# A change to a kernel

A Trainium2 kernel in Tile for eight cores. Each change is traced through the code before it is run; then its result is given, and at the end why.

## The inputs

From the reference program:

~~~python
kernel_name = 'mk_prb_d2_jaxref_r8_2aea45'
~~~

The reference program's inputs, by name, type and shape, before any split over the cores:

~~~text
L0_attn_qkv: bfloat16 [8, 256, 256]
L0_attn_in_proj: bfloat16 [768, 256]
L0_attn_in_proj_bias: bfloat16 [768]
L0_attn_out_w: bfloat16 [256, 256]
L0_attn_out_b: bfloat16 [256]
L0_attn_alibi_slopes: bfloat16 [16]
L0_ffn_Wg: bfloat16 [8, 256, 256]
L0_ffn_Wu: bfloat16 [8, 256, 256]
L0_ffn_Wd: bfloat16 [8, 256, 256]
L0_ffn_Wr: bfloat16 [256, 8]
L0_ffn_temperature: bfloat16 [1]
L1_attn_Wq: bfloat16 [16, 256, 16]
L1_attn_bq: bfloat16 [16, 16]
L1_attn_Wk: bfloat16 [16, 256, 16]
L1_attn_bk: bfloat16 [16, 16]
L1_attn_Wv: bfloat16 [16, 256, 16]
L1_attn_bv: bfloat16 [16, 16]
L1_attn_Wo: bfloat16 [256, 256]
L1_attn_bo: bfloat16 [256]
L1_ffn_W1: bfloat16 [1024, 256]
L1_ffn_b1: bfloat16 [1024]
L1_ffn_W2: bfloat16 [256, 1024]
L1_ffn_b2: bfloat16 [256]
~~~

## The kernel

This version passes the check below.

~~~python
import math
import concourse.tile as tile
from concourse import mybir
from concourse.kernels.custom_comms.mesh import tile_mesh_allgather_device
F32 = mybir.dt.float32
BF = mybir.dt.bfloat16
OP = mybir.AluOpType
AF = mybir.ActivationFunctionType
AX = mybir.AxisListType
GROUPS = [list(range(8))]
ALL = ("core_a", "core_b", "hbm")
NEG = -30000.0
GC = 1.0 / math.e
GL = 0.5 - math.log(4.0 / 3.0)
GU = 0.5
def input_shard_spec():
    return {
        "L0_attn_qkv": (ALL, None, None),
        "L1_ffn_W1": (ALL, None),
        "L1_ffn_W2": (None, ALL),
    }
USE_MAX = False
def kernel(tc, ins, outs):
    nc = tc.nc
    out = outs[0]
    ins = {k: v[tuple(slice(None) for _ in v.shape)] for k, v in ins.items()}
    V, S, G, PE, SP = nc.vector, nc.scalar, nc.gpsimd, nc.tensor, nc.sync
    with (
        tc.sbuf_pool(name="const", bufs=1) as cp,
        tc.sbuf_pool(name="work", bufs=1) as wp,
        tc.sbuf_pool(name="roll", bufs=3) as rp,
        tc.psum_pool(name="ps_sc", bufs=3) as psc,
        tc.psum_pool(name="ps_mm", bufs=1) as pmm,
        tc.psum_pool(name="ps_acc", bufs=1) as pacc,
        nc.allow_low_precision(reason="bf16 operands"),
        nc.allow_non_contiguous_dma(reason="small strided loads"),
    ):
        def mm(shape, dt=F32, name="mmt"):
            return pmm.tile(shape, dt, tag="mm", name=name)
        def sc(name="sct"):
            return psc.tile([128, 2, 512], F32, tag="sc", name=name)
        NOSYNC = mybir.DependencyInfo(mybir.DependencyClass.NoSync, mybir.DependencyReason.DATA)
        last_in = {}
        def after(inst, prev):
            tc.add_manual_dep(inst.ins, prev.ins.name, NOSYNC, reason="order")
        def chain(key, inst):
            if key in last_in:
                after(inst, last_in[key])
            last_in[key] = inst
            return inst
        keep = []
        def mul(t, o, lhsT, rhs, start):
            keep.append(t)
            return chain(id(t), PE.matmul(o, lhsT, rhs, start=start, stop=True, skip_group_check=True))
        def tr(t, o, src, idn):
            keep.append(t)
            return chain(id(t), PE.transpose(o, src, idn))
        S.preload_act_table(AF.Exp)
        x = cp.tile([128, 2, 256], BF, name="x")
        SP.dma_start(out=x[:], in_=ins["L0_attn_qkv"][0].rearrange("(t p) d -> p t d", p=128))
        inp = cp.tile([128, 6, 256], BF, name="inp")
        S.dma_start(out=inp[:], in_=ins["L0_attn_in_proj"].rearrange("(t p) d -> p t d", p=128))
        aug0 = cp.tile([128, 1024], BF, name="aug0")
        aug1 = cp.tile([128, 1024], BF, name="aug1")
        rows = cp.tile([128, 1024], BF, name="rows")
        V.memset(aug0[:], 0.0)
        V.memset(rows[:], 0.0)
        G.memset(aug1[:], 0.0)
        bias = ins["L0_attn_in_proj_bias"]
        hv = lambda a: a.rearrange("o (h j) -> o h j", j=32)
        slp = cp.tile([1, 16], BF, name="slp")
        SP.dma_start(out=slp[:], in_=ins["L0_attn_alibi_slopes"].unsqueeze(0))
        SP.dma_start(out=hv(aug0[0:1, :])[:, :, 0:16], in_=bias[0:512].unsqueeze(0).rearrange("o (h j) -> o h j", j=16))
        SP.dma_start(out=rows[0:1, 0:256], in_=bias[512:768].unsqueeze(0))
        wr = cp.tile([128, 2, 8], BF, name="wr")
        SP.dma_start(out=wr[:], in_=ins["L0_ffn_Wr"].rearrange("(c p) e -> p c e", p=128))
        temp = cp.tile([128, 1], BF, name="temp")
        SP.dma_start(out=temp[:], in_=ins["L0_ffn_temperature"].unsqueeze(0).to_broadcast([128, 1]))
        outw = cp.tile([128, 2, 256], BF, name="outw")
        S.dma_start(out=outw[:], in_=ins["L0_attn_out_w"].rearrange("(t p) d -> p t d", p=128))
        w1s = cp.tile([128, 256], BF, name="w1s")
        w2s = cp.tile([128, 2, 128], BF, name="w2s")
        wg, wu, wd = [], [], []
        for e2 in range(4):
            for lst, nm in ((wg, "Wg"), (wu, "Wu"), (wd, "Wd")):
                t = cp.tile([128, 2, 2, 256], BF, name=f"{nm}{e2}")
                SP.dma_start(out=t[:], in_=ins["L0_ffn_" + nm][2 * e2:2 * e2 + 2].rearrange("e (c p) f -> p e c f", p=128))
                lst += [t[:, 0], t[:, 1]]
            if e2 == 0:
                SP.dma_start(out=w1s[:], in_=ins["L1_ffn_W1"][:, :])
                SP.dma_start(out=w2s[:], in_=ins["L1_ffn_W2"].rearrange("(c p) h -> p c h", p=128))
                SP.dma_start(out=rows[0:1, 256:512], in_=ins["L0_attn_out_b"].unsqueeze(0))
        ident = cp.tile([128, 128], BF, name="ident")
        identf = cp.tile([128, 128], F32, name="identf")
        mhalf = cp.tile([128, 2], F32, name="mhalf")
        V.memset(identf[:], 0.0)
        G.memset(mhalf[:], -0.5)
        G.affine_select(out=identf[:], in_=identf[:], compare_op=OP.not_equal, fill=1.0, base=0, pattern=[[-1, 128]], channel_multiplier=1)
        V.tensor_copy(out=ident[:], in_=identf[:])
        onesm = cp.tile([128, 128], BF, name="onesm")
        V.memset(onesm[:], 1.0)
        onesf = cp.tile([128, 128], F32, name="onesf")
        V.memset(onesf[:], 1.0)
        posf = cp.tile([1, 256], F32, name="posf")
        G.iota(posf[:], pattern=[[1, 256]], base=0, channel_multiplier=0, allow_small_or_imprecise_dtypes=True)
        augr = cp.tile([128, 256], BF, name="augr")
        V.memset(augr[:], 0.0)
        V.memset(augr[0:1, :], 1.0)
        V.tensor_copy(out=augr[32:33, :], in_=posf[:])
        maskn = cp.tile([128, 128], BF, name="maskn")
        V.memset(maskn[:], 0.0)
        G.affine_select(out=maskn[:], in_=maskn[:], compare_op=OP.is_ge, fill=NEG, base=0, pattern=[[-1, 128]], channel_multiplier=1)
        ar = lambda t, p, n, j: hv(t[p:p + 1, n:n + 512])[:, :, j]
        V.tensor_scalar(out=ar(aug0, 0, 0, 16), in0=slp[:], scalar1=4.0, scalar2=None, op0=OP.mult)
        V.memset(ar(aug0, 32, 0, 18), 4.0)
        V.memset(ar(aug0, 32, 512, 16), 1.0)
        V.memset(ar(aug0, 0, 512, 17), 1.0)
        V.tensor_scalar(out=ar(aug0, 0, 512, 18), in0=slp[:], scalar1=-1.0, scalar2=None, op0=OP.mult)
        def layernorm(src, hi, full=None):
            st = wp.tile([128, 2, 6], F32, name="lnst")
            mv = wp.tile([128, 2, 2], F32, name="lnmv")
            rs = wp.tile([128, 2], F32, name="lnrs")
            for t in range(2):
                V.bn_stats(out=st[:, t, :], in_=src[:, t, :])
                V.bn_aggr(out=mv[:, t, :], in_=st[:, t, :])
            V.tensor_scalar(out=rs[:], in0=mv[:, :, 1], scalar1=1e-5, scalar2=None, op0=OP.add)
            G.tensor_tensor(out=rs[:], in0=rs[:], in1=mhalf[:], op=OP.pow)
            for dst in (hi, full):
                if dst is not None:
                    for t in range(2):
                        V.tensor_scalar(out=dst[:, t, :], in0=src[:, t, :], scalar1=mv[:, t, 0:1], scalar2=rs[:, t:t + 1], op0=OP.subtract, op1=OP.mult)
        def transposed(src, nm):
            dst = wp.tile([128, 2, 256], BF, name=nm)
            ps = mm([128, 2, 256], BF)
            for c in range(2):
                for t in range(2):
                    tr(ps, ps[:, c, t * 128:(t + 1) * 128], src[:, t, c * 128:(c + 1) * 128], ident[:])
            V.tensor_copy(out=dst[:], in_=ps[:])
            return dst
        def project_bias(aug, vrow):
            tiles = []
            for k in range(2):
                ps = sc()
                for g in range(4):
                    mul(ps, ps[:, g // 2, (g % 2) * 256:(g % 2 + 1) * 256], aug[:, k * 512 + g * 128:k * 512 + (g + 1) * 128], augr[:], start=(g % 2 == 0))
                tiles.append(ps)
            pv = sc()
            for t in range(2):
                mul(pv, pv[:, t, 0:256], augr[:, 0:128], rows[:, vrow:vrow + 256], start=True)
            return tiles, pv
        def project(pre, wq, wk, wv, xnT):
            tiles, pv = pre
            res = []
            for k, (w, nm, s) in enumerate(((wq, "q", 0.25), (wk, "k", 1.0))):
                dst = wp.tile([128, 4, 256], BF, name=f"{nm}T")
                ps = tiles[k]
                for g in range(4):
                    for c in range(2):
                        mul(ps, ps[:, g // 2, (g % 2) * 256:(g % 2 + 1) * 256], w[:, c, g * 128:(g + 1) * 128], xnT[:, c, :], start=False)
                S.activation(out=dst[:, 0:2, :].rearrange("p g q -> p (g q)"), in_=ps[:, 0, :], func=AF.Copy, scale=s)
                V.tensor_scalar(out=dst[:, 2:4, :].rearrange("p g q -> p (g q)"), in0=ps[:, 1, :], scalar1=s, scalar2=None, op0=OP.mult)
                res.append(dst)
            vaug = wp.tile([128, 2, 16, 17], BF, name="vaug")
            G.memset(vaug[:, :, :, 16], 1.0)
            for t in range(2):
                for c in range(2):
                    mul(pv, pv[:, t, 0:256], xnT[:, c, t * 128:(t + 1) * 128], wv[:, c, :], start=False)
            S.activation(out=vaug[:, :, :, 0:16], in_=pv[:, :, 0:256].rearrange("p t (h j) -> p t h j", j=16), func=AF.Copy)
            return res[0], res[1], vaug
        def subtract_max(qT, kT):
            mpad = wp.tile([128, 2, 4, 4, 32], BF, name="mpad")
            G.memset(mpad[:], 0.0)
            for sp in range(2):
                ps = sc()
                for i in range(2):
                    mul(ps, ps[:, i, :], ident[:], maskn[:].unsqueeze(1).to_broadcast([128, 4, 128]), start=True)
                for g in range(4):
                    for i in range(2):
                        s = sp * 2 + i
                        mul(ps, ps[:, i, g * 128:(g + 1) * 128], qT[32 * s:32 * s + 32, g, 0:128], kT[32 * s:32 * s + 32, g, 0:128], start=False)
                V.tensor_reduce(out=mpad[:, 0, :, sp * 2:sp * 2 + 2, 17].rearrange("p g s -> p s g"), in_=ps[:].rearrange("p i (g k) -> p i g k", g=4), axis=AX.X, op=OP.max, negate=True)
            for sp in range(2):
                for gp in range(2):
                    ps = sc()
                    for i in range(2):
                        mul(ps, ps[:, i, :].rearrange("p (g k) -> p g k", g=2)[:, :, 128:256], ident[:], maskn[:].unsqueeze(1).to_broadcast([128, 2, 128]), start=True)
                    for gl in range(2):
                        for i in range(2):
                            s, g = sp * 2 + i, gp * 2 + gl
                            mul(ps, ps[:, i, gl * 256:(gl + 1) * 256], qT[32 * s:32 * s + 32, g, 128:256], kT[32 * s:32 * s + 32, g, :], start=False)
                    V.tensor_reduce(out=mpad[:, 1, gp * 2:gp * 2 + 2, sp * 2:sp * 2 + 2, 17].rearrange("p g s -> p s g"), in_=ps[:].rearrange("p i (g k) -> p i g k", g=2), axis=AX.X, op=OP.max, negate=True)
            mT = mm([128, 4, 256], BF)
            for qt in range(2):
                for g in range(4):
                    tr(mT, mT[:, g, qt * 128:(qt + 1) * 128], mpad[:, qt, g, :, :].rearrange("p s j -> p (s j)"), ident[:])
            V.tensor_tensor(out=qT[:], in0=qT[:], in1=mT[:], op=OP.add)
        def attention(qT, kT, vaug, floor, exp_after=None):
            P0 = wp.tile([128, 2, 2, 2, 2, 256], BF, name="P0")
            P1 = wp.tile([128, 2, 2, 4, 128], BF, name="P1")
            lastexp = None
            def ex(o, i):
                nonlocal lastexp
                lastexp = S.activation(out=o, in_=i, func=AF.Exp)
                if exp_after is not None:
                    after(lastexp, exp_after)
            for sp in range(2):
                ps = sc()
                for g in range(4):
                    for i in range(2):
                        s = sp * 2 + i
                        mul(ps, ps[:, i, g * 128:(g + 1) * 128], kT[32 * s:32 * s + 32, g, 128:256], qT[32 * s:32 * s + 32, g, 128:256], start=True)
                ex(P1[:, sp].rearrange("p i g q -> p i (g q)"), ps[:])
                d1 = P1[:, sp].rearrange("p i g q -> p (i g) q")
                G.affine_select(out=d1, in_=d1, compare_op=OP.is_ge, fill=0.0, base=0, pattern=[[0, 8], [1, 128]], channel_multiplier=-1)
                for gp in range(2):
                    ps = sc()
                    for gl in range(2):
                        for i in range(2):
                            s, g = sp * 2 + i, gp * 2 + gl
                            mul(ps, ps[:, i, gl * 256:(gl + 1) * 256], kT[32 * s:32 * s + 32, g, 0:128], qT[32 * s:32 * s + 32, g, :], start=True)
                    ex(P0[:, sp, gp].rearrange("p i g q -> p i (g q)"), ps[:])
                    dg = P0[:, sp, gp, :, :, 0:128].rearrange("p i g q -> p (i g) q")
                    G.affine_select(out=dg, in_=dg, compare_op=OP.is_ge, fill=0.0, base=0, pattern=[[0, 4], [1, 128]], channel_multiplier=-1)
                if floor:
                    for gp in range(2):
                        ps = sc()
                        for i in range(2):
                            mul(ps, ps[:, i, :], onesm[:], P0[:, sp, gp, i].rearrange("p g q -> p (g q)"), start=True)
                            mul(ps, ps[:, i, :].rearrange("p (g q) -> p g q", g=2)[:, :, 128:256], onesm[:], P1[:, sp, i, gp * 2:gp * 2 + 2, :], start=False)
                        p0 = P0[:, sp, gp].rearrange("p i g q -> p i (g q)")
                        V.scalar_tensor_tensor(out=p0, in0=ps[:], scalar=1e-10, in1=p0, op0=OP.mult, op1=OP.max)
                        for i in range(2):
                            p1 = P1[:, sp, i, gp * 2:gp * 2 + 2, :]
                            V.scalar_tensor_tensor(out=p1, in0=ps[:, i, :].rearrange("p (g q) -> p g q", g=2)[:, :, 128:256], scalar=1e-10, in1=p1, op0=OP.mult, op1=OP.max)
            att = wp.tile([128, 2, 256], BF, name="att")
            if floor:
                cs = wp.tile([128, 256], F32, name="cs")
                ps = mm([128, 256])
                mul(ps, ps[:].rearrange("p (h j) -> p h j", j=16), onesm[:], vaug[:, 1, :, 0:16], start=True)
                S.activation(out=cs[:], in_=ps[:], func=AF.Copy, scale=1e-10)
            pv = sc()
            pvv = pv[:, :, 0:272].rearrange("p t (h j) -> p t h j", j=17)
            for qt in range(2):
                for h in range(16):
                    g, s = divmod(h, 4)
                    sp, i = divmod(s, 2)
                    gp, gl = divmod(g, 2)
                    mul(pv, pvv[:, qt, h, :], P0[:, sp, gp, i, gl, qt * 128:(qt + 1) * 128], vaug[:, 0, h, :], start=True)
                    if qt == 1:
                        mul(pv, pvv[:, qt, h, :], P1[:, sp, i, g, :], vaug[:, 1, h, :], start=False)
            ri = wp.tile([128, 2, 16], F32, name="ri")
            V.reciprocal(out=ri[:], in_=pvv[:, :, :, 16])
            for qt in range(2):
                rb = ri[:, qt, :].unsqueeze(2).to_broadcast([128, 16, 16])
                if floor and qt == 0:
                    af = wp.tile([128, 16, 16], F32, name="af")
                    V.tensor_tensor(out=af[:], in0=pvv[:, qt, :, 0:16], in1=rb, op=OP.mult)
                    V.tensor_tensor(out=att[:, qt, :], in0=af[:].rearrange("p h j -> p (h j)"), in1=cs[:], op=OP.add)
                else:
                    V.tensor_tensor(out=att[:, qt, :].rearrange("p (h j) -> p h j", j=16), in0=pvv[:, qt, :, 0:16], in1=rb, op=OP.mult)
            return att, lastexp
        xh = wp.tile([128, 2, 256], BF, name="xh")
        xn = wp.tile([128, 2, 256], F32, name="xn0")
        layernorm(x, xh, xn)
        xnT = transposed(xh, "xnT0")
        pre0 = project_bias(aug0, 0)
        wq0 = cp.tile([128, 2, 512], BF, name="wq0")
        wk0 = cp.tile([128, 2, 512], BF, name="wk0")
        wv0 = cp.tile([128, 2, 256], BF, name="wv0")
        ow0 = cp.tile([128, 2, 256], BF, name="ow0")
        G.memset(wq0[:], 0.0)
        G.memset(wk0[:], 0.0)
        def flip(k, dst):
            ps = mm([128, 2, 256], BF)
            for c in range(2):
                for j in range(2):
                    src = outw[:, j, c * 128:(c + 1) * 128] if k == 3 else inp[:, 2 * k + j, c * 128:(c + 1) * 128]
                    tr(ps, ps[:, c, j * 128:(j + 1) * 128], src, ident[:])
            if k < 2:
                S.activation(out=dst[:].rearrange("p c (h j) -> p c h j", j=32)[:, :, :, 0:16], in_=ps[:].rearrange("p c (h j) -> p c h j", j=16), func=AF.Copy)
            else:
                S.activation(out=dst[:], in_=ps[:], func=AF.Copy)
        for k, dst in enumerate((wq0, wk0, wv0)):
            flip(k, dst)
        qT, kT, vaug = project(pre0, wq0, wk0, wv0, xnT)
        xl = wp.tile([128, 2, 256], BF, name="xl")
        V.tensor_tensor(out=xl[:], in0=xn[:], in1=xh[:], op=OP.subtract)
        xlT = transposed(xl, "xlT")
        lg = mm([128, 2, 8])
        for t in range(2):
            n = 0
            for src in (xnT, xlT):
                for c in range(2):
                    mul(lg, lg[:, t, :], src[:, c, t * 128:(t + 1) * 128], wr[:, c, :], start=(n == 0))
                    n += 1
        T8 = lambda nm, n=8: wp.tile([128, 2, n], F32, name=nm)
        sct = wp.tile([128, 1], F32, name="sctmp")
        V.reciprocal(out=sct[:], in_=temp[:])
        V.tensor_scalar(out=sct[:], in0=sct[:], scalar1=0.5, scalar2=None, op0=OP.mult)
        inh = T8("inh")
        S.activation(out=inh[:], in_=lg[:], func=AF.Tanh, scale=sct[:])
        V.tensor_scalar(out=inh[:], in0=inh[:], scalar1=0.5, scalar2=0.5, op0=OP.mult, op1=OP.add)
        zone, dist = T8("zone"), T8("dist")
        V.tensor_scalar(out=dist[:], in0=inh[:], scalar1=-GC, scalar2=None, op0=OP.add)
        V.scalar_tensor_tensor(out=dist[:], in0=dist[:], scalar=-1.0, in1=dist[:], op0=OP.mult, op1=OP.max)
        wz = T8("wz")
        S.activation(out=wz[:], in_=dist[:], func=AF.Exp, scale=-10.0)
        fbv = T8("fbv", 16)
        V.memset(fbv[:], -1.0)
        for j in range(6):
            V.memset(fbv[:, :, 8 + j], -2.0 - j)
        S.activation(out=fbv[:, :, 0:8], in_=dist[:], func=AF.Exp, scale=-1.0 / 0.3)
        V.tensor_scalar(out=zone[:], in0=inh[:], scalar1=float(GL), scalar2=None, op0=OP.is_ge)
        V.scalar_tensor_tensor(out=zone[:], in0=inh[:], scalar=float(GU), in1=zone[:], op0=OP.is_le, op1=OP.mult)
        V.tensor_tensor(out=wz[:], in0=wz[:], in1=zone[:], op=OP.mult)
        top = T8("top")
        fr = T8("fr", 16)
        for t in range(2):
            V.max(out=top[:, t, :], in_=fbv[:, t, 0:8])
        V.tensor_copy(out=top[:, :, 2:8], in_=fbv[:, :, 8:14])
        for t in range(2):
            V.match_replace(out=fr[:, t, :], in_to_replace=top[:, t, :], in_values=fbv[:, t, :], imm_value=-100.0)
        fw = T8("fw")
        V.scalar_tensor_tensor(out=fw[:], in0=fr[:, :, 0:8], scalar=-100.0, in1=fbv[:, :, 0:8], op0=OP.is_equal, op1=OP.mult)
        ws, fs, no = T8("ws", 1), T8("fs", 1), T8("no", 1)
        bc8 = lambda a: a[:].to_broadcast([128, 2, 8])
        V.tensor_reduce(out=ws[:], in_=wz[:], axis=AX.X, op=OP.add)
        V.tensor_reduce(out=fs[:], in_=fw[:], axis=AX.X, op=OP.add)
        V.tensor_scalar(out=fs[:], in0=fs[:], scalar1=1e-8, scalar2=None, op0=OP.max)
        V.reciprocal(out=fs[:], in_=fs[:])
        V.tensor_scalar(out=no[:], in0=ws[:], scalar1=1e-8, scalar2=None, op0=OP.is_lt)
        V.tensor_tensor(out=fw[:], in0=fw[:], in1=bc8(fs), op=OP.mult)
        V.tensor_tensor(out=fw[:], in0=fw[:], in1=wz[:], op=OP.subtract)
        V.tensor_tensor(out=fw[:], in0=fw[:], in1=bc8(no), op=OP.mult)
        V.tensor_tensor(out=wz[:], in0=wz[:], in1=fw[:], op=OP.add)
        V.tensor_reduce(out=ws[:], in_=wz[:], axis=AX.X, op=OP.add)
        V.tensor_scalar(out=ws[:], in0=ws[:], scalar1=1e-8, scalar2=None, op0=OP.max)
        V.reciprocal(out=ws[:], in_=ws[:])
        wgt = wp.tile([128, 2, 8], BF, name="wgt")
        V.tensor_tensor(out=wgt[:], in0=wz[:], in1=bc8(ws), op=OP.mult)
        wb = wp.tile([128, 8, 256], BF, name="wb")
        for ep in range(4):
            ps = mm([128, 2, 256])
            for i in range(2):
                for t in range(2):
                    mul(ps, ps[:, i, t * 128:(t + 1) * 128], wgt[:, t, 2 * ep + i:2 * ep + i + 1].to_broadcast([128, 128]), ident[:], start=True)
            S.activation(out=wb[:, 2 * ep:2 * ep + 2, :], in_=ps[:], func=AF.Copy)
        acc = pacc.tile([128, 2, 256], F32, name="acc")
        mul(acc, acc[:], augr[:, 0:128], rows[:, 256:512].unsqueeze(1).to_broadcast([128, 2, 256]), start=True)
        if USE_MAX:
            subtract_max(qT, kT)
        att, lexp = attention(qT, kT, vaug, True)
        flip(3, ow0)
        attT = transposed(att, "attT")
        for t in range(2):
            for c in range(2):
                mul(acc, acc[:, t, :], attT[:, c, t * 128:(t + 1) * 128], ow0[:, c, :], start=False)
        for e in range(8):
            xw = rp.tile([128, 2, 256], BF, name="xw")
            (G if e in (2, 4, 6) else V).tensor_tensor(out=xw[:], in0=xnT[:], in1=wb[:, e:e + 1, :].to_broadcast([128, 2, 256]), op=OP.mult)
            ps = sc()
            for k, (w, src) in enumerate(((wg[e], xnT), (wu[e], xw))):
                for f in range(2):
                    for c in range(2):
                        mul(ps, ps[:, k, f * 256:(f + 1) * 256], w[:, c, f * 128:(f + 1) * 128], src[:, c, :], start=(c == 0))
            sg_ = rp.tile([128, 512], BF, name="silu")
            lsilu = S.activation(out=sg_[:], in_=ps[:, 0, :], func=AF.Silu)
            after(lsilu, lexp)
            hT = rp.tile([128, 2, 256], BF, name="hT")
            V.tensor_tensor(out=hT[:].rearrange("p f q -> p (f q)"), in0=sg_[:], in1=ps[:, 1, :], op=OP.mult)
            for t in range(2):
                for f in range(2):
                    mul(acc, acc[:, t, :], hT[:, f, t * 128:(t + 1) * 128], wd[e][:, f, :], start=False)
        x1 = wp.tile([128, 2, 256], F32, name="x1")
        for t in range(2):
            V.tensor_tensor(out=x1[:, t, :], in0=x[:, t, :], in1=acc[:, t, :], op=OP.add)
        SP.dma_start(out=hv(aug1[0:1, 0:512])[:, :, 0:16], in_=ins["L1_attn_bq"].unsqueeze(0))
        SP.dma_start(out=hv(aug1[0:1, 512:1024])[:, :, 0:16], in_=ins["L1_attn_bk"].unsqueeze(0))
        SP.dma_start(out=rows[0:1, 512:768], in_=ins["L1_attn_bv"].rearrange("h j -> (h j)").unsqueeze(0))
        SP.dma_start(out=rows[0:1, 768:1024], in_=ins["L1_attn_bo"].unsqueeze(0))
        G.memset(ar(aug1, 0, 512, 17), 1.0)
        b1t = cp.tile([128, 8], BF, name="b1t")
        SP.dma_start(out=b1t[:], in_=ins["L1_ffn_b1"].rearrange("(t p) -> p t", p=128))
        b1f = cp.tile([128, 8], F32, name="b1f")
        G.tensor_copy(out=b1f[:], in_=b1t[:])
        b2t = cp.tile([128, 256], BF, name="b2t")
        SP.dma_start(out=b2t[:], in_=ins["L1_ffn_b2"].unsqueeze(0).to_broadcast([128, 256]))
        wq1 = cp.tile([128, 2, 512], BF, name="wq1")
        wk1 = cp.tile([128, 2, 512], BF, name="wk1")
        wv1 = cp.tile([128, 2, 256], BF, name="wv1")
        wo1 = cp.tile([128, 2, 256], BF, name="wo1")
        G.memset(wq1[:], 0.0)
        G.memset(wk1[:], 0.0)
        for c in range(2):
            for t, nm in ((wq1, "Wq"), (wk1, "Wk")):
                SP.dma_start(out=t[:, c, :].rearrange("p (h j) -> p h j", j=32)[:, :, 0:16],
                             in_=ins["L1_attn_" + nm][:, c * 128:(c + 1) * 128, :].rearrange("h p j -> p h j"))
            SP.dma_start(out=wv1[:, c, :].rearrange("p (h j) -> p h j", j=16),
                         in_=ins["L1_attn_Wv"][:, c * 128:(c + 1) * 128, :].rearrange("h p j -> p h j"))
        SP.dma_start(out=wo1[:], in_=ins["L1_attn_Wo"].rearrange("(c p) d -> p c d", p=128))
        am = wp.tile([128, 2], F32, name="am")
        V.tensor_reduce(out=am[:, 0:1], in_=w1s[:], axis=AX.X, op=OP.max, apply_absolute_value=True)
        V.tensor_reduce(out=am[:, 1:2], in_=w2s[:], axis=AX.XY, op=OP.max, apply_absolute_value=True)
        ps = mm([1, 2, 128])
        for k in range(2):
            tr(ps, ps[:, k, :], am[:, k:k + 1], identf[:])
        amx = wp.tile([1, 2], F32, name="amx")
        V.tensor_reduce(out=amx[:], in_=ps[:], axis=AX.X, op=OP.max)
        amg = wp.tile([1, 8, 2], F32, name="amg")
        tile_mesh_allgather_device(tc, amg[:], amx[:], "R p f -> S p R f", replica_groups=GROUPS)
        ps = mm([128, 16])
        mul(ps, ps[:], onesf[0:1, :], amg[:].rearrange("p r f -> p (r f)"), start=True)
        dl = wp.tile([128, 2], F32, name="dl")
        V.tensor_reduce(out=dl[:], in_=ps[:].rearrange("p (r f) -> p f r", f=2), axis=AX.X, op=OP.max)
        V.tensor_scalar(out=dl[:], in0=dl[:], scalar1=0.05, scalar2=None, op0=OP.mult)
        ndl = wp.tile([128, 2], F32, name="ndl")
        V.tensor_scalar(out=ndl[:], in0=dl[:], scalar1=-1.0, scalar2=None, op0=OP.mult)
        stt = wp.tile([128, 4], F32, name="stt")
        nts = []
        for k, w in ((0, w1s[:]), (1, w2s[:].rearrange("p c h -> p (c h)"))):
            t1 = wp.tile([128, 256], BF, name="t1")
            nt = wp.tile([128, 256], BF, name=f"nt{k}")
            V.tensor_scalar(out=t1[:], in0=w, scalar1=dl[:, k:k + 1], scalar2=None, op0=OP.is_gt)
            V.scalar_tensor_tensor(out=nt[:], in0=w, scalar=ndl[:, k:k + 1], in1=t1[:], op0=OP.is_lt, op1=OP.subtract)
            pr = wp.tile([128, 256], F32, name="pr")
            V.tensor_tensor(out=pr[:], in0=w, in1=nt[:], op=OP.mult)
            V.tensor_reduce(out=stt[:, 2 * k:2 * k + 1], in_=pr[:], axis=AX.X, op=OP.add)
            V.tensor_reduce(out=stt[:, 2 * k + 1:2 * k + 2], in_=nt[:], axis=AX.X, op=OP.add, apply_absolute_value=True)
            nts.append(nt)
        ps = mm([1, 4])
        mul(ps, ps[:], onesf[:, 0:1], stt[:], start=True)
        ssm = wp.tile([1, 4], F32, name="ssm")
        V.tensor_copy(out=ssm[:], in_=ps[:])
        ssg = wp.tile([1, 8, 4], F32, name="ssg")
        tile_mesh_allgather_device(tc, ssg[:], ssm[:], "R p f -> S p R f", replica_groups=GROUPS)
        ps = mm([128, 32])
        mul(ps, ps[:], onesf[0:1, :], ssg[:].rearrange("p r f -> p (r f)"), start=True)
        sg = wp.tile([128, 4], F32, name="sg")
        V.tensor_reduce(out=sg[:], in_=ps[:].rearrange("p (r f) -> p f r", f=4), axis=AX.X, op=OP.add)
        cnt = wp.tile([128, 2], F32, name="cnt")
        V.tensor_scalar(out=cnt[:], in0=sg[:].rearrange("p (k f) -> p k f", f=2)[:, :, 1], scalar1=1.0, scalar2=None, op0=OP.max)
        V.reciprocal(out=cnt[:], in_=cnt[:])
        nal = wp.tile([128, 2], F32, name="nal")
        V.tensor_tensor(out=nal[:], in0=sg[:].rearrange("p (k f) -> p k f", f=2)[:, :, 0], in1=cnt[:], op=OP.mult)
        tmine = wp.tile([128, 512], BF, name="tmine")
        ps = mm([128, 512], BF)
        for c in range(2):
            tr(ps, ps[:, c * 128:(c + 1) * 128], nts[0][:, c * 128:(c + 1) * 128], ident[:])
        for c in range(2):
            tr(ps, ps[:, 256 + c * 128:256 + (c + 1) * 128], nts[1][:, c * 128:(c + 1) * 128], ident[:])
        S.activation(out=tmine[:], in_=ps[:], func=AF.Copy)
        tall = cp.tile([128, 8, 512], BF, name="tall")
        tile_mesh_allgather_device(tc, tall[:], tmine[:], "R p f -> S p R f", replica_groups=GROUPS)
        xn1 = wp.tile([128, 2, 256], BF, name="xn1")
        layernorm(x1, xn1)
        xnT1 = transposed(xn1, "xnT1")
        pre1 = project_bias(aug1, 512)
        qT, kT, vaug = project(pre1, wq1, wk1, wv1, xnT1)
        hg = wp.tile([128, 8, 256], BF, name="hg")
        for r4 in range(2):
            ps = sc()
            for i in range(4):
                r = 4 * r4 + i
                o = ps[:, i // 2, (i % 2) * 256:(i % 2 + 1) * 256]
                for c in range(2):
                    mul(ps, o, tall[:, r, c * 128:(c + 1) * 128], xnT1[:, c, :], start=(c == 0))
                lgelu = S.activation(out=hg[:, r, :], in_=o, func=AF.Gelu, scale=nal[:, 0:1], bias=b1f[:, r:r + 1])
        yps = mm([128, 2, 256])
        for t in range(2):
            for r in range(8):
                mul(yps, yps[:, t, :], hg[:, r, t * 128:(t + 1) * 128], tall[:, r, 256:512], start=(r == 0))
        y = wp.tile([128, 2, 256], F32, name="y")
        V.scalar_tensor_tensor(out=y[:], in0=yps[:], scalar=nal[:, 1:2], in1=b2t[:].unsqueeze(1).to_broadcast([128, 2, 256]), op0=OP.mult, op1=OP.add)
        ym = wp.tile([128, 1], F32, name="ym")
        V.tensor_reduce(out=ym[:], in_=y[:], axis=AX.XY, op=OP.max, apply_absolute_value=True)
        ps = mm([1, 128])
        tr(ps, ps[:], ym[:], identf[:])
        ymx = wp.tile([1, 1], F32, name="ymx")
        V.tensor_reduce(out=ymx[:], in_=ps[:], axis=AX.X, op=OP.max)
        ymg = wp.tile([1, 8, 1], F32, name="ymg")
        tile_mesh_allgather_device(tc, ymg[:], ymx[:], "R p f -> S p R f", replica_groups=GROUPS)
        if USE_MAX:
            subtract_max(qT, kT)
        att, _ = attention(qT, kT, vaug, False, exp_after=lgelu)
        attT = transposed(att, "attT")
        acc = pacc.tile([128, 2, 256], F32, name="acc")
        mul(acc, acc[:], augr[:, 0:128], rows[:, 768:1024].unsqueeze(1).to_broadcast([128, 2, 256]), start=True)
        for t in range(2):
            for c in range(2):
                mul(acc, acc[:, t, :], attT[:, c, t * 128:(t + 1) * 128], wo1[:, c, :], start=False)
        ps = mm([128, 8])
        mul(ps, ps[:], onesf[0:1, :], ymg[:].rearrange("p r f -> p (r f)"), start=True)
        qs = wp.tile([128, 1], F32, name="qs")
        V.tensor_reduce(out=qs[:], in_=ps[:], axis=AX.X, op=OP.max)
        V.tensor_scalar(out=qs[:], in0=qs[:], scalar1=float(1.0 / 7.0), scalar2=1e-8, op0=OP.mult, op1=OP.add)
        qi = wp.tile([128, 1], F32, name="qi")
        V.reciprocal(out=qi[:], in_=qs[:])
        MAGIC = 12582912.0
        q = wp.tile([128, 2, 256], F32, name="q")
        V.tensor_scalar(out=q[:], in0=y[:], scalar1=qi[:], scalar2=MAGIC, op0=OP.mult, op1=OP.add)
        V.tensor_scalar(out=q[:], in0=q[:], scalar1=-MAGIC, scalar2=7.0, op0=OP.add, op1=OP.min)
        V.tensor_scalar(out=q[:], in0=q[:], scalar1=-7.0, scalar2=qs[:], op0=OP.max, op1=OP.mult)
        V.tensor_tensor(out=q[:], in0=q[:], in1=x1[:], op=OP.add)
        fin = wp.tile([128, 2, 256], BF, name="fin")
        V.tensor_tensor(out=fin[:], in0=q[:], in1=acc[:], op=OP.add)
        every = wp.tile([128, 8, 512], BF, name="every")
        tile_mesh_allgather_device(tc, every[:], fin[:].rearrange("p t d -> p (t d)"), "R p f -> S p R f", replica_groups=GROUPS)
        for b in range(8):
            SP.dma_start(out=out[b].rearrange("(t p) d -> p t d", p=128), in_=every[:, b, :].rearrange("p (t d) -> p t d", t=2))
~~~

## The check

Each version is built for the chip and then run in the instruction-level simulator with its race detector on. The run must end, and the outputs must be finite and agree with the reference within bounds. A version can fail by a data race, a semaphore race, a deadlock, NaN or inf, wrong values, a read of memory that it has not written, or a refusal by the build. The simulator fills memory that was never written with NaN and refuses most reads of bytes that still belong to an earlier tile. Tile gives a tile its slot at its first write; tiles of one tag take their slots in the order in which the code first writes them, while other ready work may be reordered; a deadlock over slots is found when the kernel is built.

## Change 1, to the kernel above

~~~diff
--- before.py
+++ after.py
@@ -2,6 +2,7 @@
 import concourse.tile as tile
 from concourse import mybir
 from concourse.kernels.custom_comms.mesh import tile_mesh_allgather_device
+from concourse.replica_groups import get_cc_xor_peer_info
 F32 = mybir.dt.float32
 BF = mybir.dt.bfloat16
 OP = mybir.AluOpType
@@ -19,7 +20,7 @@
         "L1_ffn_W1": (ALL, None),
         "L1_ffn_W2": (None, ALL),
     }
-USE_MAX = False
+SUM_LO, SUM_HI = 1e-20, 1e30
 def kernel(tc, ins, outs):
     nc = tc.nc
     out = outs[0]
@@ -194,7 +195,7 @@
                 for g in range(4):
                     tr(mT, mT[:, g, qt * 128:(qt + 1) * 128], mpad[:, qt, g, :, :].rearrange("p s j -> p (s j)"), ident[:])
             V.tensor_tensor(out=qT[:], in0=qT[:], in1=mT[:], op=OP.add)
-        def attention(qT, kT, vaug, floor, exp_after=None):
+        def attention(qT, kT, vaug, floor, exp_after=None, safe=None):
             P0 = wp.tile([128, 2, 2, 2, 2, 256], BF, name="P0")
             P1 = wp.tile([128, 2, 2, 4, 128], BF, name="P1")
             lastexp = None
@@ -249,6 +250,11 @@
                     if qt == 1:
                         mul(pv, pvv[:, qt, h, :], P1[:, sp, i, g, :], vaug[:, 1, h, :], start=False)
             ri = wp.tile([128, 2, 16], F32, name="ri")
+            if safe is not None:
+                lo = wp.tile([128, 2, 16], F32, name="lo")
+                V.tensor_scalar(out=lo[:], in0=pvv[:, :, :, 16], scalar1=SUM_LO, scalar2=None, op0=OP.is_ge)
+                V.scalar_tensor_tensor(out=lo[:], in0=pvv[:, :, :, 16], scalar=SUM_HI, in1=lo[:], op0=OP.is_le, op1=OP.mult)
+                V.tensor_reduce(out=safe, in_=lo[:], axis=AX.XY, op=OP.add)
             V.reciprocal(out=ri[:], in_=pvv[:, :, :, 16])
             for qt in range(2):
                 rb = ri[:, qt, :].unsqueeze(2).to_broadcast([128, 16, 16])
@@ -345,35 +351,39 @@
                 for t in range(2):
                     mul(ps, ps[:, i, t * 128:(t + 1) * 128], wgt[:, t, 2 * ep + i:2 * ep + i + 1].to_broadcast([128, 128]), ident[:], start=True)
             S.activation(out=wb[:, 2 * ep:2 * ep + 2, :], in_=ps[:], func=AF.Copy)
-        acc = pacc.tile([128, 2, 256], F32, name="acc")
-        mul(acc, acc[:], augr[:, 0:128], rows[:, 256:512].unsqueeze(1).to_broadcast([128, 2, 256]), start=True)
-        if USE_MAX:
-            subtract_max(qT, kT)
-        att, lexp = attention(qT, kT, vaug, True)
         flip(3, ow0)
-        attT = transposed(att, "attT")
-        for t in range(2):
-            for c in range(2):
-                mul(acc, acc[:, t, :], attT[:, c, t * 128:(t + 1) * 128], ow0[:, c, :], start=False)
-        for e in range(8):
-            xw = rp.tile([128, 2, 256], BF, name="xw")
-            (G if e in (2, 4, 6) else V).tensor_tensor(out=xw[:], in0=xnT[:], in1=wb[:, e:e + 1, :].to_broadcast([128, 2, 256]), op=OP.mult)
-            ps = sc()
-            for k, (w, src) in enumerate(((wg[e], xnT), (wu[e], xw))):
-                for f in range(2):
-                    for c in range(2):
-                        mul(ps, ps[:, k, f * 256:(f + 1) * 256], w[:, c, f * 128:(f + 1) * 128], src[:, c, :], start=(c == 0))
-            sg_ = rp.tile([128, 512], BF, name="silu")
-            lsilu = S.activation(out=sg_[:], in_=ps[:, 0, :], func=AF.Silu)
-            after(lsilu, lexp)
-            hT = rp.tile([128, 2, 256], BF, name="hT")
-            V.tensor_tensor(out=hT[:].rearrange("p f q -> p (f q)"), in0=sg_[:], in1=ps[:, 1, :], op=OP.mult)
-            for t in range(2):
-                for f in range(2):
-                    mul(acc, acc[:, t, :], hT[:, f, t * 128:(t + 1) * 128], wd[e][:, f, :], start=False)
-        x1 = wp.tile([128, 2, 256], F32, name="x1")
-        for t in range(2):
-            V.tensor_tensor(out=x1[:, t, :], in0=x[:, t, :], in1=acc[:, t, :], op=OP.add)
+        def attention_and_experts(true_max, safe):
+            acc = pacc.tile([128, 2, 256], F32, name="acc")
+            mul(acc, acc[:], augr[:, 0:128], rows[:, 256:512].unsqueeze(1).to_broadcast([128, 2, 256]), start=True)
+            if true_max:
+                subtract_max(qT, kT)
+            att, lexp = attention(qT, kT, vaug, True, safe=safe)
+            attT = transposed(att, "attT")
+            for t in range(2):
+                for c in range(2):
+                    mul(acc, acc[:, t, :], attT[:, c, t * 128:(t + 1) * 128], ow0[:, c, :], start=False)
+            for e in range(8):
+                xw = rp.tile([128, 2, 256], BF, name="xw")
+                (G if e in (2, 4, 6) else V).tensor_tensor(out=xw[:], in0=xnT[:], in1=wb[:, e:e + 1, :].to_broadcast([128, 2, 256]), op=OP.mult)
+                ps = sc()
+                for k, (w, src) in enumerate(((wg[e], xnT), (wu[e], xw))):
+                    for f in range(2):
+                        for c in range(2):
+                            mul(ps, ps[:, k, f * 256:(f + 1) * 256], w[:, c, f * 128:(f + 1) * 128], src[:, c, :], start=(c == 0))
+                sg_ = rp.tile([128, 512], BF, name="silu")
+                lsilu = S.activation(out=sg_[:], in_=ps[:, 0, :], func=AF.Silu)
+                after(lsilu, lexp)
+                hT = rp.tile([128, 2, 256], BF, name="hT")
+                V.tensor_tensor(out=hT[:].rearrange("p f q -> p (f q)"), in0=sg_[:], in1=ps[:, 1, :], op=OP.mult)
+                for t in range(2):
+                    for f in range(2):
+                        mul(acc, acc[:, t, :], hT[:, f, t * 128:(t + 1) * 128], wd[e][:, f, :], start=False)
+            x1 = wp.tile([128, 2, 256], F32, name="x1")
+            for t in range(2):
+                V.tensor_tensor(out=x1[:, t, :], in0=x[:, t, :], in1=acc[:, t, :], op=OP.add)
+            return x1
+        safe = wp.tile([128, 2], F32, name="safe")
+        x1 = attention_and_experts(False, safe[:, 0:1])
         SP.dma_start(out=hv(aug1[0:1, 0:512])[:, :, 0:16], in_=ins["L1_attn_bq"].unsqueeze(0))
         SP.dma_start(out=hv(aug1[0:1, 512:1024])[:, :, 0:16], in_=ins["L1_attn_bk"].unsqueeze(0))
         SP.dma_start(out=rows[0:1, 512:768], in_=ins["L1_attn_bv"].rearrange("h j -> (h j)").unsqueeze(0))
@@ -451,59 +461,94 @@
         S.activation(out=tmine[:], in_=ps[:], func=AF.Copy)
         tall = cp.tile([128, 8, 512], BF, name="tall")
         tile_mesh_allgather_device(tc, tall[:], tmine[:], "R p f -> S p R f", replica_groups=GROUPS)
-        xn1 = wp.tile([128, 2, 256], BF, name="xn1")
-        layernorm(x1, xn1)
-        xnT1 = transposed(xn1, "xnT1")
-        pre1 = project_bias(aug1, 512)
-        qT, kT, vaug = project(pre1, wq1, wk1, wv1, xnT1)
-        hg = wp.tile([128, 8, 256], BF, name="hg")
-        for r4 in range(2):
-            ps = sc()
-            for i in range(4):
-                r = 4 * r4 + i
-                o = ps[:, i // 2, (i % 2) * 256:(i % 2 + 1) * 256]
+        def layer1(x1, true_max, safe):
+            xn1 = wp.tile([128, 2, 256], BF, name="xn1")
+            layernorm(x1, xn1)
+            xnT1 = transposed(xn1, "xnT1")
+            pre1 = project_bias(aug1, 512)
+            qT, kT, vaug = project(pre1, wq1, wk1, wv1, xnT1)
+            hg = wp.tile([128, 8, 256], BF, name="hg")
+            for r4 in range(2):
+                ps = sc()
+                for i in range(4):
+                    r = 4 * r4 + i
+                    o = ps[:, i // 2, (i % 2) * 256:(i % 2 + 1) * 256]
+                    for c in range(2):
+                        mul(ps, o, tall[:, r, c * 128:(c + 1) * 128], xnT1[:, c, :], start=(c == 0))
+                    lgelu = S.activation(out=hg[:, r, :], in_=o, func=AF.Gelu, scale=nal[:, 0:1], bias=b1f[:, r:r + 1])
+            yps = mm([128, 2, 256])
+            for t in range(2):
+                for r in range(8):
+                    mul(yps, yps[:, t, :], hg[:, r, t * 128:(t + 1) * 128], tall[:, r, 256:512], start=(r == 0))
+            y = wp.tile([128, 2, 256], F32, name="y")
+            V.scalar_tensor_tensor(out=y[:], in0=yps[:], scalar=nal[:, 1:2], in1=b2t[:].unsqueeze(1).to_broadcast([128, 2, 256]), op0=OP.mult, op1=OP.add)
+            ym = wp.tile([128, 1], F32, name="ym")
+            V.tensor_reduce(out=ym[:], in_=y[:], axis=AX.XY, op=OP.max, apply_absolute_value=True)
+            ps = mm([1, 128])
+            tr(ps, ps[:], ym[:], identf[:])
+            ymx = wp.tile([1, 1], F32, name="ymx")
+            V.tensor_reduce(out=ymx[:], in_=ps[:], axis=AX.X, op=OP.max)
+            ymg = wp.tile([1, 8, 1], F32, name="ymg")
+            tile_mesh_allgather_device(tc, ymg[:], ymx[:], "R p f -> S p R f", replica_groups=GROUPS)
+            if true_max:
+                subtract_max(qT, kT)
+            att, _ = attention(qT, kT, vaug, False, exp_after=lgelu, safe=safe)
+            attT = transposed(att, "attT")
+            acc = pacc.tile([128, 2, 256], F32, name="acc")
+            mul(acc, acc[:], augr[:, 0:128], rows[:, 768:1024].unsqueeze(1).to_broadcast([128, 2, 256]), start=True)
+            for t in range(2):
                 for c in range(2):
-                    mul(ps, o, tall[:, r, c * 128:(c + 1) * 128], xnT1[:, c, :], start=(c == 0))
-                lgelu = S.activation(out=hg[:, r, :], in_=o, func=AF.Gelu, scale=nal[:, 0:1], bias=b1f[:, r:r + 1])
-        yps = mm([128, 2, 256])
-        for t in range(2):
-            for r in range(8):
-                mul(yps, yps[:, t, :], hg[:, r, t * 128:(t + 1) * 128], tall[:, r, 256:512], start=(r == 0))
-        y = wp.tile([128, 2, 256], F32, name="y")
-        V.scalar_tensor_tensor(out=y[:], in0=yps[:], scalar=nal[:, 1:2], in1=b2t[:].unsqueeze(1).to_broadcast([128, 2, 256]), op0=OP.mult, op1=OP.add)
-        ym = wp.tile([128, 1], F32, name="ym")
-        V.tensor_reduce(out=ym[:], in_=y[:], axis=AX.XY, op=OP.max, apply_absolute_value=True)
-        ps = mm([1, 128])
-        tr(ps, ps[:], ym[:], identf[:])
-        ymx = wp.tile([1, 1], F32, name="ymx")
-        V.tensor_reduce(out=ymx[:], in_=ps[:], axis=AX.X, op=OP.max)
-        ymg = wp.tile([1, 8, 1], F32, name="ymg")
-        tile_mesh_allgather_device(tc, ymg[:], ymx[:], "R p f -> S p R f", replica_groups=GROUPS)
-        if USE_MAX:
-            subtract_max(qT, kT)
-        att, _ = attention(qT, kT, vaug, False, exp_after=lgelu)
-        attT = transposed(att, "attT")
-        acc = pacc.tile([128, 2, 256], F32, name="acc")
-        mul(acc, acc[:], augr[:, 0:128], rows[:, 768:1024].unsqueeze(1).to_broadcast([128, 2, 256]), start=True)
-        for t in range(2):
-            for c in range(2):
-                mul(acc, acc[:, t, :], attT[:, c, t * 128:(t + 1) * 128], wo1[:, c, :], start=False)
-        ps = mm([128, 8])
-        mul(ps, ps[:], onesf[0:1, :], ymg[:].rearrange("p r f -> p (r f)"), start=True)
-        qs = wp.tile([128, 1], F32, name="qs")
-        V.tensor_reduce(out=qs[:], in_=ps[:], axis=AX.X, op=OP.max)
-        V.tensor_scalar(out=qs[:], in0=qs[:], scalar1=float(1.0 / 7.0), scalar2=1e-8, op0=OP.mult, op1=OP.add)
-        qi = wp.tile([128, 1], F32, name="qi")
-        V.reciprocal(out=qi[:], in_=qs[:])
-        MAGIC = 12582912.0
-        q = wp.tile([128, 2, 256], F32, name="q")
-        V.tensor_scalar(out=q[:], in0=y[:], scalar1=qi[:], scalar2=MAGIC, op0=OP.mult, op1=OP.add)
-        V.tensor_scalar(out=q[:], in0=q[:], scalar1=-MAGIC, scalar2=7.0, op0=OP.add, op1=OP.min)
-        V.tensor_scalar(out=q[:], in0=q[:], scalar1=-7.0, scalar2=qs[:], op0=OP.max, op1=OP.mult)
-        V.tensor_tensor(out=q[:], in0=q[:], in1=x1[:], op=OP.add)
-        fin = wp.tile([128, 2, 256], BF, name="fin")
-        V.tensor_tensor(out=fin[:], in0=q[:], in1=acc[:], op=OP.add)
+                    mul(acc, acc[:, t, :], attT[:, c, t * 128:(t + 1) * 128], wo1[:, c, :], start=False)
+            ps = mm([128, 8])
+            mul(ps, ps[:], onesf[0:1, :], ymg[:].rearrange("p r f -> p (r f)"), start=True)
+            qs = wp.tile([128, 1], F32, name="qs")
+            V.tensor_reduce(out=qs[:], in_=ps[:], axis=AX.X, op=OP.max)
+            V.tensor_scalar(out=qs[:], in0=qs[:], scalar1=float(1.0 / 7.0), scalar2=1e-8, op0=OP.mult, op1=OP.add)
+            qi = wp.tile([128, 1], F32, name="qi")
+            V.reciprocal(out=qi[:], in_=qs[:])
+            MAGIC = 12582912.0
+            q = wp.tile([128, 2, 256], F32, name="q")
+            V.tensor_scalar(out=q[:], in0=y[:], scalar1=qi[:], scalar2=MAGIC, op0=OP.mult, op1=OP.add)
+            V.tensor_scalar(out=q[:], in0=q[:], scalar1=-MAGIC, scalar2=7.0, op0=OP.add, op1=OP.min)
+            V.tensor_scalar(out=q[:], in0=q[:], scalar1=-7.0, scalar2=qs[:], op0=OP.max, op1=OP.mult)
+            V.tensor_tensor(out=q[:], in0=q[:], in1=x1[:], op=OP.add)
+            fin = wp.tile([128, 2, 256], BF, name="fin")
+            V.tensor_tensor(out=fin[:], in0=q[:], in1=acc[:], op=OP.add)
+            return fin
+        fin = layer1(x1, False, safe[:, 1:2])
+        ps = mm([1, 2])
+        mul(ps, ps[:], onesf[:, 0:1], safe[:], start=True)
+        sfm = wp.tile([1, 1], F32, name="sfm")
+        V.tensor_reduce(out=sfm[:], in_=ps[:], axis=AX.X, op=OP.add)
+        sfg = wp.tile([1, 8, 1], F32, name="sfg")
+        tile_mesh_allgather_device(tc, sfg[:], sfm[:], "R p f -> S p R f", replica_groups=GROUPS)
+        sfs = wp.tile([1, 1], F32, name="sfs")
+        V.tensor_reduce(out=sfs[:], in_=sfg[:].rearrange("p r f -> p (r f)"), axis=AX.X, op=OP.add)
+        sfi = wp.tile([1, 1], mybir.dt.int32, name="sfi")
+        V.tensor_copy(out=sfi[:], in_=sfs[:])
         every = wp.tile([128, 8, 512], BF, name="every")
-        tile_mesh_allgather_device(tc, every[:], fin[:].rearrange("p t d -> p (t d)"), "R p f -> S p R f", replica_groups=GROUPS)
-        for b in range(8):
-            SP.dma_start(out=out[b].rearrange("(t p) d -> p t d", p=128), in_=every[:, b, :].rearrange("p (t d) -> p t d", t=2))
+        with tc.collective(replica_groups=GROUPS, shared_outs=[every[:]], sems=1, alternate_barrier_sems=True) as cc:
+            cc.wait_entry_barrier(synchronizes=[every[:]])
+            (recv,) = cc.sems
+            view = lambda t: t.rearrange("p (t d) -> p t d", t=2)
+            row = lambda b: out[b].rearrange("(t p) d -> p t d", p=128)
+            for arm in tc.SwitchCoreId([mybir.EngineType.Pool, mybir.EngineType.SP, mybir.EngineType.Activation], n=128):
+                r = arm.logical % 8
+                to0 = lambda k: get_cc_xor_peer_info(arm.logical - r + k, k, node_id_4=arm.node_id_4)
+                if r:
+                    peer = to0(r)
+                    cc.remote_dma(every[:, r, :], fin[:].rearrange("p t d -> p (t d)"), remote_sem=recv, pid=peer.peer_pid,
+                                  routing_id=peer.peer_routing_id, dma_engine_mask=peer.peer_dma_mask)
+                else:
+                    SP.dma_start(out=row(0), in_=fin[:])
+                    cc.wait_inc(recv, sum(to0(k).peer_dma_mask.bit_count() for k in range(1, 8)), acquire=[every[:]])
+                    for b in range(1, 8):
+                        (S if b % 2 else SP).dma_start(out=row(b), in_=view(every[:, b, :]))
+        count = nc.values_load(sfi[:], min_val=0, max_val=65536)
+        with tc.If(count < 65536):
+            x1 = attention_and_experts(True, None)
+            fin = layer1(x1, True, None)
+            again = wp.tile([128, 8, 512], BF, name="again")
+            tile_mesh_allgather_device(tc, again[:], fin[:].rearrange("p t d -> p (t d)"), "R p f -> S p R f", replica_groups=GROUPS)
+            for b in range(8):
+                SP.dma_start(out=out[b].rearrange("(t p) d -> p t d", p=128), in_=again[:, b, :].rearrange("p (t d) -> p t d", t=2))
~~~

### Trace

1. The hunks, in order.
 - The import adds `get_cc_xor_peer_info`. `USE_MAX` goes, and `SUM_LO, SUM_HI` come.
 - `attention` gains `safe`. With it come a `wp` tile `lo` [128,2,16] F32, two reads of the `pv` row sums in PSUM, and a reduce into a column of `safe`.
 - `flip(3, ow0)` moves ahead of attention (PSUM tag `mm`).
 - Layer 0's attention and experts become `attention_and_experts(true_max, safe)`, returning `x1` (tags `acc`, `sc`, `mm`, `xw`, `silu`, `hT`, `x1`).
 - Layer 1 becomes `layer1(x1, true_max, safe)`, with its own local `qT, kT, vaug`.
 - New tiles `safe`, `sfm`, `sfg`, `sfs`, `sfi` make a count over the cores.
 - The last allgather becomes a `tc.collective` gather to core 0, with semaphore `recv`.
 - A `tc.If(count < 65536)` runs both functions again with the true maximum, and gathers into `again` (8 KiB per partition).

2. New operands in `attention`. `V.tensor_scalar(out=lo[:], in0=pvv[:, :, :, 16], ...)` has one PSUM input. `V.scalar_tensor_tensor(... in0=pvv[:, :, :, 16] ... in1=lo[:])` has one PSUM and one SBUF input, which respects the one-PSUM-tensor limit that the Trainium skill gives for VectorE on its PSUM page. `lo` is written before it is read. The reduce over XY yields at most 2 × 16 = 32 per partition. In the second call `safe=None` skips these lines. The operands are legal.

3. Does the constant 65536 agree? Each partition gives 32 per layer, two layers give 64, 128 partitions give 8192 per core, and 8 cores give 65536. `mul(ps, ps[:], onesf[:, 0:1], safe[:], start=True)` sums the partitions into [1,2], and `sfm` adds the two columns. The integers are below 2^24, so fp32 holds them exactly. Both columns of `safe` are written, one per first-pass call, before this matmul. The count is right.

4. PSUM space. `sc` has 3 buffers of two banks, so 6; `mm` has 1 and `acc` has 1, which makes 8 of 8. The new `ps = mm([1, 2])` reuses the tag `mm`. `flip(3, ow0)` now takes `mm` after the last `wb` copy and before attention's `cs`; each `mm` user is copied out by the following activation or tensor_copy. No bank is added, and no `mm` tile is read after a later one is written.

5. What does the second pass of layer 0 read? The body of `attention_and_experts` names `qT`, `kT`, `vaug`, `xnT`, `wb`, `rows`, `augr`, `ow0`, `wg`, `wu`, `wd` and `x` from the enclosing function. `xnT` is named `xnT0` by `transposed(xh, "xnT0")`, and layer 1 uses `"xnT1"`, so it has its own slot. `wb` is allocated once. `rows[:, 256:512]` is not overwritten by the layer 1 loads, which go to 512:1024. These stay valid.

6. Which `qT` does the closure hold inside the If? Before the change, `qT, kT, vaug = project(pre1, ...)` at kernel level rebound the names to the layer 1 tiles. Now that assignment stands inside `layer1`, so it makes locals. The kernel-level names stay bound to the tiles from `project(pre0, wq0, wk0, wv0, xnT)`. By value that is what a layer 0 repeat needs: the first pass does not alter `qT`, since `subtract_max` runs only under `true_max`.

7. Which slots do those tiles own? `project` makes `dst = wp.tile([128, 4, 256], BF, name=f"{nm}T")`, hence `qT` and `kT`, and `wp.tile(..., name="vaug")`. The pool is `wp` with `bufs=1`. Could the tag be the variable `dst` rather than the name? Then the `qT` and `kT` of a single call would share one slot while both are read by attention, and the passing kernel could not build. So the tag follows the name, and there is one slot each for `qT`, `kT` and `vaug`, used by both layers.

8. Running the tag `qT` in code order:
 - Write 1: layer 0's `project`, tile A, takes the only slot.
 - Reads of A: the matmuls of the first `attention_and_experts(False, ...)`.
 - Write 2: `layer1(x1, False, ...)` calls `project`, and tile B needs that slot at `S.activation(out=dst[:, 0:2, :]...)`.
 - Reads of A again: `with tc.If(count < 65536): x1 = attention_and_experts(True, None)` calls `subtract_max(qT, kT)`, which reads and writes A, and then attention reads A.

 The release of A depends on all accessors of A, including those in the If. B's first write needs that release.

9. Can the If run before B is written? Its condition is `count = nc.values_load(sfi[:], ...)`. `sfi` comes from `sfs`, that from `sfg`, that from `sfm`, and that from `safe`, whose column `safe[:, 1:2]` is written by layer 1's attention, which reads B. So B waits for A's release, A's release waits for the If, and the If waits for B. The If is also scheduled as a unit, so its reads of A cannot be pulled out ahead. `kT` and `vaug` close the same ring. It does not depend on whether the branch is taken, because slots are assigned when the kernel is built.

10. Other tags in the second pass. `x1`: the outer tile is read by the first `layer1` in `V.tensor_tensor(out=q[:], ... in1=x1[:])`, and the If's new `x1` follows that. `fin` is read by the collective before the If's `fin` is written. `P0`, `att`, `acc`, `hg`, `y`: each earlier tile's last read comes before the If. `nal`, `tall`, `b1f` and the layer 1 weights are allocated once. None of these makes a ring.

11. The gather: core r above 0 sends `fin` into `every[:, r, :]`; core 0 waits for the sum of the peers' mask bit counts with `acquire=[every[:]]`, then stores rows 1 to 7, row 0 coming from its own `fin`. `every[:, 0, :]` is never read. Only core 0 writes `out` on the normal path; which cores' output the check reads is not printed. The Trainium skill does not say whether an allgather may stand inside a conditional block.

12. Weighing. The ring over `qT`, `kT` and `vaug` is certain on every schedule and is met while slots are assigned, before any simulated race or value. An earlier refusal, over the collective in the If or the collective calls, would rest on unseen builder code. The forecast is a deadlock over slots, found at the build.

Verdict before the run: it deadlocks (chance of passing: 6 in 100).

### Result

The version deadlocked.

~~~text
concourse.bass_interp.DeadlockException: Deadlock detected!
Tile vaug_847 (needed by I-848, InstMemset from kernel.py::165) is waiting for a slot of tag 'vaug' (without tag= or offset=, a tile's tag is its name) of pool 'work' (bufs=1); all of that tag's slots are held by vaug_272.
Tile qT_825 (needed by I-834, InstActivation from kernel.py::161) is waiting for a slot of tag 'qT' (without tag= or offset=, a tile's tag is its name) of pool 'work' (bufs=1); all of that tag's slots are held by qT_250.
Tile kT_836 (needed by I-845, InstActivation from kernel.py::161) is waiting for a slot of tag 'kT' (without tag= or offset=, a tile's tag is its name) of pool 'work' (bufs=1); all of that tag's slots are held by kT_261.
Tile sct_855 (needed by I-856, InstMatmult from kernel.py::55) is waiting for a slot of tag 'sc' of pool 'ps_sc' (bufs=3); all of that tag's slots are held by sct_812, sct_817, sct_822.
If the tiles on a line above must be live at the same time, raise bufs= for their tag or give some of them another tag.
Core 0, ins I-835, InstTensorScalarPtr from kernel.py::162 deadlocked waiting for instruction I-834, InstActivation from kernel.py::161 to complete in instruction I-835
Core 0, ins I-846, InstTensorScalarPtr from kernel.py::162 deadlocked waiting for instruction I-845, InstActivation from kernel.py::161 to complete in instruction I-846
Core 0, ins I-857, InstMatmult from kernel.py::55 deadlocked waiting for instruction I-856, InstMatmult from kernel.py::55 to start in instruction I-857
Core 0, ins I-858, InstActivation from kernel.py::478 deadlocked waiting for instruction I-857, InstMatmult from kernel.py::55 to complete in instruction I-858
Core 0, ins I-859, InstMatmult from kernel.py::55 deadlocked waiting for instruction I-858, InstActivation from kernel.py::478 to complete in instruction I-859
Core 0, ins I-859, InstMatmult from kernel.py::55 deadlocked waiting for instruction I-857, InstMatmult from kernel.py::55 to start in instruction I-859
[cut]
~~~

## Trying a fix

Steps 7 to 9 found this fault: `qT_825`, `kT_836` and `vaug_847` are layer 1's tiles, waiting behind `qT_250`, `kT_261` and `vaug_272`, which the If still reads. The `sct_855` line follows from that. Layer 1 needs its own names; the message is cut.

~~~diff
--- before.py
+++ after.py
@@ -150,9 +150,9 @@
                 mul(pv, pv[:, t, 0:256], augr[:, 0:128], rows[:, vrow:vrow + 256], start=True)
             return tiles, pv
-        def project(pre, wq, wk, wv, xnT):
+        def project(pre, wq, wk, wv, xnT, layer):
             tiles, pv = pre
             res = []
             for k, (w, nm, s) in enumerate(((wq, "q", 0.25), (wk, "k", 1.0))):
-                dst = wp.tile([128, 4, 256], BF, name=f"{nm}T")
+                dst = wp.tile([128, 4, 256], BF, name=f"{nm}T{layer}")
                 ps = tiles[k]
                 for g in range(4):
@@ -162,5 +162,5 @@
                 V.tensor_scalar(out=dst[:, 2:4, :].rearrange("p g q -> p (g q)"), in0=ps[:, 1, :], scalar1=s, scalar2=None, op0=OP.mult)
                 res.append(dst)
-            vaug = wp.tile([128, 2, 16, 17], BF, name="vaug")
+            vaug = wp.tile([128, 2, 16, 17], BF, name=f"vaug{layer}")
             G.memset(vaug[:, :, :, 16], 1.0)
             for t in range(2):
@@ -289,5 +289,5 @@
         for k, dst in enumerate((wq0, wk0, wv0)):
             flip(k, dst)
-        qT, kT, vaug = project(pre0, wq0, wk0, wv0, xnT)
+        qT, kT, vaug = project(pre0, wq0, wk0, wv0, xnT, 0)
         xl = wp.tile([128, 2, 256], BF, name="xl")
         V.tensor_tensor(out=xl[:], in0=xn[:], in1=xh[:], op=OP.subtract)
@@ -467,5 +467,5 @@
             xnT1 = transposed(xn1, "xnT1")
             pre1 = project_bias(aug1, 512)
-            qT, kT, vaug = project(pre1, wq1, wk1, wv1, xnT1)
+            qT, kT, vaug = project(pre1, wq1, wk1, wv1, xnT1, 1)
             hg = wp.tile([128, 8, 256], BF, name="hg")
             for r4 in range(2):
~~~

Layer 0's three tiles keep their slots through the If, and layer 1's two passes share three others, the second after the first pass's last read. The cost is 2048 + 2048 + 1088 = 5184 bytes per partition, on a total of roughly 140 KiB, so space holds. PSUM is unchanged. The remaining risk is a second fault behind this one: the allgathers inside the If, or the gather to core 0 with its mask counts. Chance of passing: 73 in 100.

The patched version passed the check.

The pass confirms the cause, and it bears out that no second fault was hidden for this check; the patched version was not run on a chip. The patch cures the fault and adds no order. It gives up 5184 bytes per partition and no part of the change. Another place to mend is `subtract_max` and `attention` in the If, which could read layer 0 tiles projected anew there. The run does not show whether the branch was taken.

## Why change 1 failed

The rule that decides the case comes from the message: without `tag=` or `offset=` a tile's tag is its name, and in a pool with `bufs=1` one slot serves one live tile. A tile that a later conditional block reads stays live until that block has used it, so where its tag has one slot the block must not depend on another tile of that tag first written between this tile's first write and the block.

In the passing kernel, layer 0's attention was the last reader of the first tiles, and it came before layer 1's `project`, so sharing the slots was harmless.

On a chip. The build stops while the instructions are being ordered, so no program exists and nothing reaches a chip.

The trace in hindsight. Step 9 decided it, on the tags of step 7 and the order of step 8. Recounted, 32 × 2 × 128 × 8 is 65536, and 8 × 512 × 2 bytes is 8 KiB.

Step 4's "each `mm` user is copied out by the following activation or tensor_copy" is too wide: `mm([1, 2])` is read by `V.tensor_reduce` and `yps` by `V.scalar_tensor_tensor`. Its conclusion stands. Step 2's "In the second call `safe=None` skips these lines" is true of the second pass, inside the If; the second call of `attention` is layer 1's first pass, which gets `safe[:, 1:2]`. In step 11 the phrase "core 0 waits for the sum" is false. `cc.wait_inc` executes nothing here; core 0's later accesses to `every`, such as the stores of rows 1 to 7, wait for the count, and the row 0 store does not.

Step 10's "None of these makes a ring" is borne out: the patched version separates only those three tags, and it passes. The same pass shows that the build accepts an allgather inside the If, which step 11 left open.

To carry over. When a later conditional block reuses tiles from an earlier phase, check for each tile's tag whether writes in between need its slot (with `bufs=1` a single new tile does), and whether the block, by its condition or by anything inside it, depends on those writes.
